# A change to a kernel

A Trainium2 kernel in raw Bass. Each change is traced through the code before it is run; then its result is given, and at the end why.

## The inputs

From the reference program:

~~~python
kernel_name = 'mk_xattn_ffn_d2_seqx_r8_8385d3'
~~~

The reference program's inputs, by name, type and shape:

~~~text
x: float32 [32, 128, 128]
ctx_1024: float32 [32, 128, 128]
L0_xattn_Wq1: float32 [16, 128, 8]
L0_xattn_bq1: float32 [16, 8]
L0_xattn_Wk1: float32 [16, 128, 8]
L0_xattn_bk1: float32 [16, 8]
L0_xattn_Wv1: float32 [16, 128, 8]
L0_xattn_bv1: float32 [16, 8]
L0_xattn_Wo1: float32 [128, 128]
L0_xattn_bo1: float32 [128]
L0_xattn_ln1_g: float32 [128]
L0_xattn_ln1_b: float32 [128]
L0_xattn_Wq2: float32 [16, 128, 8]
L0_xattn_bq2: float32 [16, 8]
L0_xattn_Wk2: float32 [16, 128, 8]
L0_xattn_bk2: float32 [16, 8]
L0_xattn_Wv2: float32 [16, 128, 8]
L0_xattn_bv2: float32 [16, 8]
L0_xattn_Wo2: float32 [128, 128]
L0_xattn_bo2: float32 [128]
L0_xattn_ln2_g: float32 [128]
L0_xattn_ln2_b: float32 [128]
L0_xattn_W_ff1: float32 [128, 256]
L0_xattn_b_ff1: float32 [256]
L0_xattn_W_ff2: float32 [256, 128]
L0_xattn_b_ff2: float32 [128]
L0_xattn_ln3_g: float32 [128]
L0_xattn_ln3_b: float32 [128]
L0_ffn_router_w: float32 [4, 128, 4]
L0_ffn_router_b: float32 [4, 4]
L0_ffn_ln_g: float32 [4, 4, 128]
L0_ffn_ln_b: float32 [4, 4, 128]
L0_ffn_w1: float32 [4, 4, 128, 512]
L0_ffn_b1: float32 [4, 4, 512]
L0_ffn_w2: float32 [4, 4, 512, 128]
L0_ffn_b2: float32 [4, 4, 128]
L1_xattn_Wk: float32 [128, 128]
L1_xattn_bk: float32 [128]
L1_xattn_Wq: float32 [128, 128]
L1_xattn_bq: float32 [128]
L1_xattn_Wv: float32 [128, 128]
L1_xattn_bv: float32 [128]
L1_xattn_Wo: float32 [128, 128]
L1_xattn_bo: float32 [128]
L1_ffn_gate_W: float32 [128, 8]
L1_ffn_W1: float32 [8, 128, 64]
L1_ffn_b1: float32 [8, 64]
L1_ffn_W2: float32 [8, 64, 128]
L1_ffn_b2: float32 [8, 128]
L1_ffn_Ws1: float32 [128, 64]
L1_ffn_bs1: float32 [64]
L1_ffn_Ws2: float32 [64, 128]
L1_ffn_bs2: float32 [128]
L1_ffn_route_scale: float32 []
~~~

## The kernel

This version passes the check below. Parts that the changes do not touch are left out, as marked.

~~~python
from contextlib import ExitStack
import numpy as np
import concourse.bass as bass
from concourse import mybir
F32 = mybir.dt.float32
F32R = mybir.dt.float32r
BF16 = mybir.dt.bfloat16
ALU = mybir.AluOpType
ACT = mybir.ActivationFunctionType
AX_X = mybir.AxisListType.X
P = 128
GB = 4
GT = GB * P
# ... lines 14 to 18 left out
C_ID, C_MQ, C_MK, C_ONE, C_HEAD = 0, P, 2 * P, 3 * P, 4 * P
# ... lines 20 to 22 left out
def Names(**things):
    return type("Names", (), things)
def some(value):
    return not isinstance(value, int) or value > 0
def held(eng, value):
    return value if isinstance(value, int) else eng.snap(value)
def group(t, g):
    return t[:, bass.ds(g * GB, GB), :]
def seq(t, g, b):
    return t[:, bass.ds(g * GB + b, 1), :]
def over_groups(eng, groups, body):
    body(0, 0, True, False)
    body(1, 1, False, False)
    with eng.Fori(0, (groups - 4) // 2) as i:
        body(2 * i + 2, 0, False, False)
        body(2 * i + 3, 1, False, False)
    body(groups - 2, 0, False, False)
    body(groups - 1, 1, False, True)
def ln_sems(sem, name):
    return Names(stats=sem(name + "_stats"), aggr=sem(name + "_aggr"), var=sem(name + "_var"),
                           root=sem(name + "_root"), norm=sem(name + "_norm"))
ROOT_STEPS = 11
MAGIC = float(0x5F3759DF)
def inverse_root(dve, s, n, t):
# ... lines 47 to 62 left out
def ln_stats(dve, s, src, t):
    for b in range(GB):
        ins = dve.bn_stats(t.st[:, b, :], src(b))
    ins.then_inc(s.stats, 1)
def ln_aggregate(dve, s, n, t):
# ... lines 68 to 80 left out
def ln_apply(dve, s, n, src, dst, t):
    dve.wait_ge(s.root, ROOT_STEPS * (n + 1))
    for b in range(GB):
        ins = dve.tensor_scalar(dst(b), src(b), t.mean[:, b:b + 1], t.rs[:, b:b + 1],
                                ALU.subtract, ALU.mult)
    ins.then_inc(s.norm, 1)
def ln_vector(dve, s, n, src, dst, t, wait_dst=None):
    ln_stats(dve, s, src, t)
    ln_aggregate(dve, s, n, t)
    inverse_root(dve, s, n, t)
    if wait_dst:
        wait_dst()
    ln_apply(dve, s, n, src, dst, t)
def diagonal(t, n, step, width):
    return bass.AP(tensor=t.tensor, offset=t.offset, ap=[list(t.ap[0]), [step, n], [1, width]])
def ln_tiles(sb, name):
    t = Names(st=sb(name + "_st", [P, GB, 6], F32), h=sb(name + "_h", [P, GB], mybir.dt.int32))
    t.sum, t.dif, t.dev, t.sq, t.mean, t.ve, t.v, t.y0, t.y1, t.y2, t.rs, t.a, t.b = (
# ... lines 99 to 105 stand in the diff
    U0 = G0 * UNITS
    S0 = G0 * GB
    C0 = (ph - 1) * NG
    LI0 = 0 if ph == 0 else NG
    SCALE = float(HD) ** -0.5
    R = HU * (HD + 1)
    with ExitStack() as ctx:
        def sb(name, shape, dt):
            return ctx.enter_context(nc.sbuf_tensor(f"{name}_{ph}", shape, dt))
# ... lines 115 to 134 left out
        OT = sb("OT", [P, GT], F32)
        Z = sb("Z", [P, GB, P], F32)
        Z2 = sb("Z2", [P, GB, P], F32)
# ... lines 138 to 143 stand in the diff
                eng.wait_ge(s.li.norm, LI0 + g + 1)
            else:
                eng.wait_ge(s.xs_ready, g + 1)
        def after_next(g):
            return not isinstance(g, int) or g + 2 < NG
# ... lines 149 to 152 left out
        block = ctx.enter_context(nc.Block())
        if cross:
            @block.sync
            def _(sp):
                def load(g, par, first, last):
                    if some(C0 + g - 1):
                        sp.wait_ge(s.c_transposed, C0 + g - 1)
                    sp.dma_start(CS[:, par, :, :], ctx_dram[bass.ds(g * GB, GB), :, :].rearrange(
                        "b s d -> s b d")).then_inc(s.c_loaded[par], 16)
                over_groups(sp, NG, load)
        @block.tensor
        def _(pe):
            def transpose_ctx(g, par):
                pe.wait_ge(s.c_loaded[par], 8 * (C0 + g - par) + 16)
                if some(G0 + g):
                    pe.wait_ge(s.v_ready, G0 + g)
                for b in range(GB):
                    ins = pe.transpose(MA[:, b * P:(b + 1) * P], CS[:, par, b, :], K.ident)
# ... lines 171 to 177 stand in the diff
                for b in range(GB):
                    ins = pe.transpose(MA[:, b * P:(b + 1) * P], XS[:, par, b, :], K.ident)
# ... lines 180 to 186 stand in the diff
                pe.wait_ge(s.q_ready, G0 + g + 1)
                pe.matmul(MA, W[:, 1, :], CT[:, par, :], start=True, stop=True).then_inc(s.k_done, 1)
# ... lines 189 to 208 left out
            def scores(g, par, u):
# ... lines 210 to 228 left out
            def weigh(g, par, u):
                b, half = u // 2, u % 2
                pe.wait_ge(s.exp_done, U0 + UNITS * g + u + 1)
                if half == 0:
                    pe.wait_ge(s.ve_ready, S0 + GB * g + b + 1)
                    if some(S0 + GB * g + b):
                        pe.wait_ge(s.on_ready, S0 + GB * g + b)
# ... lines 236 to 239 left out
            def turn_output(g, b):
                pe.wait_ge(s.os_ready, S0 + GB * g + b + 1)
                for half in range(2):
                    ins = pe.transpose(OB[:, 2 * P + half * R:2 * P + (half + 1) * R], OS[:, b % 2, half, :],
                                       K.ident[0:R, 0:R])
# ... lines 245 to 251 stand in the diff
                ins.then_inc(s.o_transposed, 1)
            def project_out(g):
                pe.wait_ge(s.ot_ready, G0 + g + 1)
                for b in range(GB):
# ... lines 256 to 261 stand in the diff
            project_q(0, 0, False)
            project_k(0, 0)
            project_v(0, 0)
            rounded_scores(0, 0, 0)
            def body(g, par, first, last):
                for u in range(UNITS):
# ... lines 268 to 280 left out
                        project_v(g + 1, 1 - par)
                    if u % 2 and (u >= 3 or not first):
# ... lines 283 to 291 stand in the diff
                        weigh(g - 1, 1 - par, UNITS - 1)
# ... lines 293 to 301 stand in the diff
                act.wait_ge(s.c_transposed, C0 + g + 1)
                if some(G0 + g - 1):
                    act.wait_ge(s.v_done, G0 + g - 1)
                act.activation(CT[:, par, :], MA, ACT.Copy).then_inc(s.ct_ready, 1)
            def xt_copy(g, par):
# ... lines 307 to 309 left out
                act.activation(XT[:, par, :], MA, ACT.Copy).then_inc(s.xt_ready, 1)
# ... lines 311 to 342 left out
            def os_copy(g, b):
# ... lines 344 to 347 left out
                act.activation(OS[:, b % 2, :, :], OB[0:R, 0:2 * P].rearrange("p (a q) -> p a q", a=2),
                               ACT.Copy).then_inc(s.os_ready, 1)
            def ot_copy(g):
                act.wait_ge(s.o_transposed, G0 + g + 1)
                if some(G0 + g):
                    act.wait_ge(s.z_done, G0 + g)
                act.activation(OT[:, :], MA, ACT.Copy).then_inc(s.ot_ready, 1)
            def exps(g, u):
                U = U0 + UNITS * g + u
                act.wait_ge(s.st_done, U + 1)
                if some(U - 1):
                    act.wait_ge(s.pv_done, U - 1)
# ... lines 360 to 365 stand in the diff
            xt_copy(0, 0)
            q_bias(0, 0)
# ... lines 368 to 370 left out
            def body(g, par, first, last):
                for u in range(UNITS):
# ... lines 373 to 376 left out
                    if u == 2 and not first:
                        ot_copy(g - 1)
                    if u == 4 and not last:
# ... lines 380 to 386 stand in the diff
                        os_copy(g - 1, GB - 1)
                    if u in (2, 4, 6):
                        os_copy(g, u // 2 - 1)
                    if u == 6 and not last:
                        q_heads(g + 1, 1 - par)
# ... lines 392 to 397 stand in the diff
                return lambda b: seq(X, g, b)
            def apply_input(g, par):
                if some(G0 + g - 1):
                    dve.wait_ge(s.x_transposed, G0 + g - 1)
                if ph == 0:
                    if some(g - 1):
                        dve.wait_ge(s.y_copied, g - 1)
                ln_apply(dve, s.li, LI0 + g, input_source(g), lambda b: XS[:, par, b:b + 1, :], tin)
            def values(g, par):
                dve.wait_ge(s.v_done, G0 + g + 1)
                if some(S0 + GB * (g - 1)):
                    dve.wait_ge(s.ve_ready, S0 + GB * (g - 1))
                dve.tensor_tensor(V[:, par, :, :], MA.rearrange("p (b d) -> p b d", b=GB),
                                  bv.unsqueeze(1).to_broadcast([P, GB, P]), ALU.add).then_inc(s.v_ready, 1)
# ... lines 412 to 418 left out
            def normalise(g, par, b):
# ... lines 420 to 424 left out
                if b == 0:
                    if some(G0 + g - 1):
                        dve.wait_ge(s.o_transposed, G0 + g - 1)
                dve.tensor_tensor(On[:, par, b, :].rearrange("p (h d) -> p h d", h=NH), o[:, :, 0:HD],
                                  rden[:, b % 2, :].unsqueeze(2).to_broadcast([P, NH, HD]),
                                  ALU.mult).then_inc(s.on_ready, 1)
            def read_output(g):
                dve.wait_ge(s.z_done, G0 + g + 1)
                if not norm_out:
                    if some(g):
# ... lines 435 to 447 stand in the diff
                ln_apply(dve, s.lo, G0 + g, lambda b: Z2[:, b, :], lambda b: Z3[:, b, :], tout)
            dve.memset(Kb[:, :, :, :].rearrange("p a r t -> p (a r t)"), 0.0).then_inc(s.zeroed, 1)
            if norm_in:
                for g in range(2):
                    ln_stats(dve, s.li, input_source(g), tin)
# ... lines 453 to 457 left out
            def body(g, par, first, last):
                for u in range(UNITS):
# ... lines 460 to 466 left out
                    if norm_in and after_next(g):
                        if u == 0:
                            ln_stats(dve, s.li, input_source(g + 2), tin)
                            ln_aggregate(dve, s.li, LI0 + g + 2, tin)
                        if u == 1:
                            inverse_root(dve, s.li, LI0 + g + 2, tin)
# ... lines 473 to 495 stand in the diff
                if ph == 1:
                    if some(G0 + g - 1):
                        pool.wait_ge(s.x_transposed, G0 + g - 1)
                    pool.tensor_copy(XS[:, par, :, :], group(Y, g)).then_inc(s.xs_ready, 1)
                if ph == 0:
                    pool.wait_ge(s.li.norm, LI0 + g + 1)
                    pool.tensor_copy(group(Y, g), XS[:, par, :, :]).then_inc(s.y_copied, 1)
            def spread(g, par, b):
                n = S0 + GB * g + b
                pool.wait_ge(s.v_ready, G0 + g + 1)
# ... lines 506 to 508 left out
                for half in range(2):
                    out = diagonal(ve[:, half, :], HU, R + HD + 1, HD)
# ... lines 511 to 523 stand in the diff
                    pool.tensor_tensor(group(Y, g), Z4[:, :, :], shift.unsqueeze(1).to_broadcast([P, GB, P]),
                                       ALU.add).then_inc(s.y_written, 1)
                else:
                    when = held(pool, G0 + g + 1)
                    pool.wait_ge(s.passed, 1)
                    pool.wait_ge(s.z_read, when)
                    pool.tensor_tensor(group(X, g), Z[:, :, :], group(X, g), ALU.add).then_inc(s.z_added, 1)
            pool.memset(Qb[:, :, :, :].rearrange("p a r t -> p (a r t)"), 0.0).then_inc(s.zeroed, 1)
            pool.memset(VE[:, :, :, :, :].rearrange("p a b h c -> p (a b h c)"), 0.0).then_inc(s.zeroed, 1)
            pool.wait_ge(s.zeroed, 3 * (ph + 1))
# ... lines 534 to 540 left out
            def body(g, par, first, last):
                spread(g, par, 1)
# ... lines 543 to 549 stand in the diff
                spread(g, par, 3)
# ... lines 551 to 664 stand in the diff
    le = L[:, :, :].unsqueeze(3).to_broadcast([P, GB, E, E])
    dve.tensor_tensor(T.gt[:, :, :, :], lj, le, ALU.is_gt).then_inc(s.select, 1)
    dve.tensor_tensor(T.ge[:, :, :, :], lj, le, ALU.is_ge).then_inc(s.select, 1)
    dve.wait_ge(s.select, k + 2)
    dve.tensor_tensor(T.ge2[:, :, :, :], T.ge[:, :, :, :],
                      tri.rearrange("p (o e j) -> p o e j", o=1, e=E).to_broadcast([P, GB, E, E]),
                      ALU.mult).then_inc(s.select, 1)
    dve.wait_ge(s.select, k + 3)
    dve.tensor_tensor(T.beat[:, :, :, :], T.gt[:, :, :, :], T.ge2[:, :, :, :], ALU.max).then_inc(s.select, 1)
    dve.wait_ge(s.select, k + 4)
    dve.tensor_reduce(T.rank[:, :, :], T.beat[:, :, :, :], AX_X, ALU.add).then_inc(s.select, 1)
    dve.wait_ge(s.select, k + 5)
    dve.tensor_scalar(T.sel[:, :, :], T.rank[:, :, :], 1.5, None, ALU.is_lt).then_inc(s.select, 1)
    dve.wait_ge(s.select, k + 6)
def select_tiles(sb, E):
    t = Names()
    t.gt, t.ge, t.ge2, t.beat = (sb(f"sel_{x}", [P, GB, E, E], F32) for x in ("gt", "ge", "ge2", "beat"))
    t.rank, t.sel = sb("sel_rank", [P, GB, E], F32), sb("sel_sel", [P, GB, E], F32)
    return t
def experts(nc, ps, s, NG, X, Y, D, K):
    NL, E, FC = D.NL, D.E, D.FC
    F = FC * P
    with ExitStack() as ctx:
        def sb(name, shape, dt):
            return ctx.enter_context(nc.sbuf_tensor("moe_" + name, shape, dt))
# ... lines 690 to 701 left out
        muS, muSb = sb("muS", [P, GB, E], F32), sb("muSb", [P, GB, E], F32)
# ... lines 703 to 709 stand in the diff
            for l in range(NL):
                over_groups(eng, NG, lambda g, par, first, last: body(l, g, par, last))
# ... lines 712 to 728 left out
        def _(pe):
# ... lines 730 to 747 left out
            def up(l, g, par, e):
# ... lines 749 to 761 left out
            def down(l, g, e):
                k = E * (NG * l + g) + e
                if some(k - 1):
                    pe.wait_ge(s.combined, k - 1)
                pe.wait_ge(s.gelu_done, FC * (k + 1))
                for b in range(GB):
                    for c in range(FC):
                        ins = pe.matmul(YB[:, e % 2, b * P:(b + 1) * P], HT[:, e % 2, c, b * P:(b + 1) * P],
                                        D.w2[:, l, e, c, :], start=c == 0, stop=c == FC - 1)
                ins.then_inc(s.y_done, 1)
# ... lines 772 to 781 left out
            def body(l, g, par, last):
                nxt = following(l, g, last)
                for e in range(E):
                    if e + 1 < E:
                        up(l, g, par, e + 1)
                    elif nxt:
                        up(*nxt, 1 - par, 0)
                    down(l, g, e)
                    if e == 0 and nxt:
                        transposes(*nxt, 1 - par)
                    if e == 1 and nxt:
                        router(*nxt, 1 - par)
            layers(pe, body)
        @block.scalar
        def _(act):
# ... lines 797 to 822 left out
            def body(l, g, par, last):
                nxt = following(l, g, last)
                for e in range(E):
                    if e + 1 < E:
                        gelu(l, g, e + 1)
                    elif nxt:
                        gelu(*nxt, 0)
                    if e == 0 and nxt:
                        high(*nxt, 1 - par)
                    if e == 2 and nxt:
                        tanh(*nxt)
            layers(act, body)
        @block.vector
# ... lines 836 to 848 stand in the diff
                if some(FC * E * (n - 1)):
# ... lines 850 to 852 left out
            def gates(l, g, par):
# ... lines 854 to 858 left out
                dve.tensor_tensor(Ls[:, :, :], RB[:, 0:GB * E].rearrange("p (b e) -> p b e", b=GB),
                                  sd[:, :].unsqueeze(2).to_broadcast([P, GB, E]), ALU.mult).then_inc(s.r_read, 1)
                dve.wait_ge(s.r_read, n + 1)
                dve.wait_ge(s.mu_ready, n + 1)
                dve.tensor_tensor(L[:, :, :], Ls[:, :, :], muSb[:, :, :], ALU.add).then_inc(s.logits, 1)
# ... lines 864 to 872 left out
            def gates_end(l, g, par):
# ... lines 874 to 883 left out
                dve.tensor_reduce(SG[:, par, :], G[:, par, :, :], AX_X, ALU.add).then_inc(s.gsum_ready, 1)
            def combine(l, g, par, e):
# ... lines 886 to 893 left out
                for b in range(GB):
                    ins = dve.scalar_tensor_tensor(
                        out=seq(Y, g, b) if e == E - 1 else ACC[:, par, b:b + 1, :],
# ... lines 897 to 908 stand in the diff
                nxt = following(l, g, last)
                for e in range(E):
                    if e == 0 and nxt:
                        norm(*nxt, 1 - par)
# ... lines 913 to 915 left out
                    if e == 1 and nxt:
# ... lines 917 to 922 stand in the diff
            def norm(l, g):
                n = NG * l + g
                pool.wait_ge(s.ln.root, ROOT_STEPS * (n + 1))
                if some(n):
                    pool.wait_ge(s.r_read, n)
                pool.tensor_tensor(sd[:, :], tl.v[:, :], tl.rs[:, :], ALU.mult).then_inc(s.sd_ready, 1)
# ... lines 929 to 940 left out
            def begin(l, g, par):
                n = NG * l + g
                pool.wait_ge(s.gsum_ready, n + 1)
                when = held(pool, E * (n - 1))
# ... lines 945 to 959 left out
            def add_to_stream(g):
                when = held(pool, E * ((NL - 1) * NG + g + 1))
# ... lines 962 to 980 left out
def last_experts(nc, ps, s, NG, X, D, K, out):
    E, H = D.E, D.H
    C = E * H // P
    HW = (C + 1) * P
    with ExitStack() as ctx:
        def sb(name, shape, dt):
            return ctx.enter_context(nc.sbuf_tensor("last_" + name, shape, dt))
# ... lines 988 to 996 left out
        sm, rsm = sb("sm", [P, GB], F32), sb("rsm", [P, GB], F32)
        XB = sb("XB", [P, 2, GB, P], F32)
        O = sb("O", [P, 2, GB, P], F32)
        tl, T = ln_tiles(sb, "t"), select_tiles(sb, E)
# ... lines 1001 to 1003 left out
        block = ctx.enter_context(nc.Block())
        @block.sync
        def _(sp):
            def body(g, par, first, last):
                sp.wait_ge(s.o_ready, g + 1)
                sp.dma_start(out[bass.ds(g * GB, GB), :, :].rearrange("b s d -> s b d"), O[:, par, :, :])\
                  .then_inc(s.stored[par], 16)
            over_groups(sp, NG, body)
            sp.wait_ge(s.stored[0], 16 * (NG // 2))
            sp.wait_ge(s.stored[1], 16 * (NG // 2))
        @block.tensor
        def _(pe):
# ... lines 1016 to 1031 left out
            def up(g, par):
# ... lines 1033 to 1056 left out
            def down(g, par):
# ... lines 1058 to 1074 left out
            def body(g, par, first, last):
                spread_gates(g, par)
                if not last:
                    up(g + 1, 1 - par)
                down(g, par)
                if after_next(g):
                    start(g + 2, par)
                if not last:
                    transpose_gates(g + 1)
                if after_next(g):
                    router(g + 2, par)
            over_groups(pe, NG, body)
        @block.scalar
        def _(act):
# ... lines 1089 to 1126 left out
            def body(g, par, first, last):
                if not last:
                    gelu(g + 1, 1 - par)
                if after_next(g):
                    high(g + 2, par)
                if not last:
                    gates(g + 1, 1 - par)
                if after_next(g):
                    expo(g + 2)
            over_groups(act, NG, body)
        @block.vector
        def _(dve):
            def norm(g, par):
                def free():
                    if some(g - 1):
                        dve.wait_ge(s.x_transposed, g - 1)
# ... lines 1143 to 1205 left out
            def body(g, par, first, last):
                apply(g, par)
                if after_next(g):
                    norm(g + 2, par)
                if not last:
                    gates(g + 1)
                result(g, par)
                if after_next(g):
                    low(g + 2, par)
                if not last:
                    split_gates(g + 1, 1 - par)
            over_groups(dve, NG, body)
        @block.gpsimd
        def _(pool):
            def body(g, par, first, last):
                when = held(pool, g - 1)
                pool.wait_ge(s.passed, 1)
                if some(when):
                    pool.wait_ge(s.o_ready, when)
                pool.tensor_tensor(XB[:, par, :, :], group(X, g), D.bs2.unsqueeze(1).to_broadcast([P, GB, P]),
                                   ALU.add).then_inc(s.xb_ready, 1)
# ... lines 1227 to 1234 stand in the diff
LAST_SEMS = ("w_high w_split x_transposed xh_ready xl_ready r_done ex_ready ex_read sig_ready score_ready select "
             "ss_ready sm_ready rsm_ready gate_ready g_transposed gt_ready gl_ready g_spread gated h_done gelu_done "
             "y_done xb_ready o_ready")
ROWS = ["bv0", "bo0", "bv1", "bo1", "bv2", "bo2", "g1", "s1", "g2", "s2", "g3", "s3", "b_ff2", "bs2"]
COLS = [("bq", 3), ("bk", 3), ("b_ff1", 2), ("scale", 1)]
def build(nc, A, dims):
    NB, NL, E0, FC0, E1, H1 = dims
    NG = NB // GB
    with ExitStack() as ctx:
        def sb(name, shape, dt=F32):
            return ctx.enter_context(nc.sbuf_tensor(name, shape, dt))
        def sem(name):
            return ctx.enter_context(nc.semaphore(name))
        def sems(prefix, names):
            return Names(**{n: sem(prefix + n) for n in names.split()})
        X, Y = sb("X", [P, NB, P]), sb("Y", [P, NB, P])
# ... lines 1251 to 1255 left out
        wf1, wf2 = sb("wf1", [P, 2 * P]), sb("wf2", [P, 2, P])
        mrw, mrb = sb("mrw", [P, NL, E0]), sb("mrb", [P, NL * E0])
        mcol = sb("mcol", [P, (2 + FC0) * NL * E0])
        lw1, lw2, lws2 = sb("lw1", [P, E1 * H1 + P]), sb("lw2", [P, E1 * H1 // P, P]), sb("lws2", [P, P])
        lgw, lb1, lb2 = sb("lgw", [P, E1]), sb("lb1", [P, E1 * H1 // P + 1]), sb("lb2", [P, P])
# ... lines 1261 to 1276 stand in the diff
        for n, k in COLS:
            col[n] = cols[:, at:at + k]
            at += k
        NE = NL * E0
        K = Names(
            ident=const[:, C_ID:C_ID + P], ones=const[:, C_ONE:C_ONE + P], head=const[:, C_HEAD:C_HEAD + 4],
# ... lines 1283 to 1287 left out
        with nc.Block() as block:
            @block.sync
            def _(sp):
                loads = [(const, A.const), (X, A.x.rearrange("b s d -> s b d")), (wa, A.wa), (rows, A.rows),
                         (cols, A.cols), (wf1, A.wf1), (wf2, A.wf2)]
                for dst, src in loads:
                    sp.dma_start(dst[:], src).then_inc(early, 16)
                for dst, src in small:
                    sp.dma_start(dst[:], src).then_inc(later, 16)
            @block.vector
            def _(dve):
                dve.wait_ge(early, 16 * 7)
                dve.tensor_copy(cb[:, :], const[:, 0:3 * P]).then_inc(cast, 1)
                dve.wait_ge(cast, 1)
# ... lines 1302 to 1308 stand in the diff
                mw1, mw2, mb2 = (large.enter_context(nc.sbuf_tensor(n, list(w.shape), F32))
                                 for n, w in (("mw1", A.mw1), ("mw2", A.mw2), ("mb2", A.mb2)))
                with nc.Block() as block:
                    @block.sync
# ... lines 1313 to 1322 stand in the diff
                    shift=mcol[:, NE:2 * NE], b1=mcol[:, 2 * NE:], b2=mb2), K)
        last_experts(nc, ps, sl, NG, X, Names(
            E=E1, H=H1, w1=lw1[:, :], w2=lw2, ws2=lws2[:, :], gw=lgw[:, :], b1=lb1, b2=lb2[:, :],
            bs2=row["bs2"], scale=col["scale"], spread=const[:, C_END:]), K, A.out)
# ... lines 1327 to 1338 left out
def kernel(**inputs):
    import concourse.bacc as _bacc
    from concourse.bass_utils import run_bass_kernel_spmd as _run
    I = {k: np.asarray(v) for k, v in inputs.items()}
    x = I["x"]
    NB = x.shape[0]
    NL, E0, _, F0 = I["L0_ffn_w1"].shape
    FC0 = F0 // P
    E1, _, H1 = I["L1_ffn_W1"].shape
# ... lines 1348 to 1384 left out
    A = Names(**{k: nc.dram_tensor(k + "_d", v.shape, F32, kind="ExternalInput").ap()
                           for k, v in arrays.items()})
    A.out = nc.dram_tensor("out_d", x.shape, F32, kind="ExternalOutput").ap()
# ... lines 1388 to 1390 left out
~~~

## The check

Each version is built for the chip and then run in the instruction-level simulator with its race detector on. The run must end, and the outputs must be finite and agree with the reference within bounds. A version can fail by a data race, a semaphore race, a deadlock, NaN or inf, wrong values, a read of memory that it has not written, or a refusal by the build. The simulator fills memory that was never written with NaN and refuses most reads of bytes that still belong to an earlier tile. The race detector takes semaphore waits and drains, with what follows from them, as order. Queue order serves between TensorE's matmuls and transposes, except in the row-tile case below; on another engine it does not order a compute instruction's write after an earlier compute instruction's read, whatever the distance. It also counts as data races, when nothing orders them, two engines on one PSUM bank and 32-partition quadrant, reads included; two matmuls from different row tiles of one tiling mode into one bank and quadrant; and two Pool instructions in which different Q7 cores both read or both write the same 16 partitions, the cores being counted from each operand's start partition. A wait on an engine's compute instruction covers its earlier compute instructions. Most reads of SBUF or PSUM bytes last written under another tensor's name are refused, padding included.

## Change 1, to the kernel above

~~~diff
--- before.py
+++ after.py
@@ -99,7 +99,7 @@
         sb(f"{name}_{x}", [P, GB], F32)
         for x in ("sum", "dif", "dev", "sq", "mean", "ve", "v", "y0", "y1", "y2", "rs", "a", "b"))
     return t
-def attention(nc, ps, s, ph, NG, X, Y, W, bq, bk, bv, bo, gain, shift, ctx_dram, K, causal):
+def attention(nc, ps, s, ph, NG, X, Y, W, bq, bk, bv, bo, gain, shift, ctx_dram, K, causal, ff=None):
     cross = ctx_dram is not None
     norm_in, norm_out = ph != 1, ph != 2
     G0 = ph * NG
@@ -138,6 +138,12 @@
         Z3 = sb("Z3", [P, GB, P], F32)
         Z4 = sb("Z4", [P, GB, P], F32)
         tin, tout = ln_tiles(sb, "ti"), ln_tiles(sb, "to")
+        if ff:
+            YS = sb("YS", [P, 2, GB, P], F32)
+            YT = sb("YT", [P, GT], F32)
+            RT = sb("RT", [P, 2, GT], F32)
+            F, F2, F3, F4, F5 = (sb(n, [P, GB, P], F32) for n in ("F", "F2", "F3", "F4", "F5"))
+            tff = ln_tiles(sb, "tf")
         SA, ST, MA, OB = ps[:, 0:2, :], ps[:, 2:6, :], ps[:, 6, :], ps[:, 7, :]
         def wait_source(eng, g):
             if norm_in:
@@ -171,7 +177,9 @@
                 ins.then_inc(s.c_transposed, 1)
             def transpose_x(g, par):
                 wait_source(pe, g)
-                if cross:
+                if ff and some(g - 2):
+                    pe.wait_ge(s.yt_ready, g - 2)
+                elif cross:
                     pe.wait_ge(s.ct_ready, C0 + g + 1)
                 elif some(G0 + g):
                     pe.wait_ge(s.v_ready, G0 + g)
@@ -180,7 +188,9 @@
                 ins.then_inc(s.x_transposed, 1)
             def project_q(g, par, after_out):
                 pe.wait_ge(s.xt_ready, G0 + g + 1)
-                if after_out:
+                if ff and some(g - 2):
+                    pe.wait_ge(s.f_read, g - 2)
+                elif after_out:
                     pe.wait_ge(s.z_read, G0 + g - 1)
                 pe.matmul(MA, W[:, 0, :], XT[:, par, :], start=True, stop=True).then_inc(s.q_done, 1)
             def project_k(g, par):
@@ -245,7 +255,9 @@
                 ins.then_inc(s.ob_turned, 1)
             def transpose_out(g, par, next_x):
                 pe.wait_ge(s.on_ready, GB * (G0 + g + 1))
-                if next_x:
+                if ff and some(g):
+                    pe.wait_ge(s.relu, 2 * g - 1)
+                elif next_x:
                     pe.wait_ge(s.xt_ready, G0 + g + 3)
                 for b in range(GB):
                     ins = pe.transpose(MA[:, b * P:(b + 1) * P], On[:, par, b, :], K.ident)
@@ -256,6 +268,23 @@
                     ins = pe.matmul(MA[:, b * P:(b + 1) * P], OT[:, b * P:(b + 1) * P], W[:, 3, :],
                                     start=True, stop=True)
                 ins.then_inc(s.z_done, 1)
+            def ff_turn(f, par, bank_read, count):
+                pe.wait_ge(s.ys_ready, f + 1)
+                pe.wait_ge(bank_read, count)
+                for b in range(GB):
+                    ins = pe.transpose(MA[:, b * P:(b + 1) * P], YS[:, par, b, :], K.ident)
+                ins.then_inc(s.y_turned, 1)
+            def ff_up(f, c, bank_read, count):
+                pe.wait_ge(s.yt_ready, f + 1)
+                pe.wait_ge(bank_read, count)
+                pe.matmul(MA, ff.w1[:, c * P:(c + 1) * P], YT[:, :], start=True, stop=True).then_inc(s.up, 1)
+            def ff_down(f):
+                pe.wait_ge(s.relu, 2 * f + 2)
+                for b in range(GB):
+                    for c in range(2):
+                        ins = pe.matmul(MA[:, b * P:(b + 1) * P], RT[:, c, b * P:(b + 1) * P], ff.w2[:, c, :],
+                                        start=c == 0, stop=c == 1)
+                ins.then_inc(s.down, 1)
             if cross:
                 transpose_ctx(0, 0)
             transpose_x(0, 0)
@@ -283,9 +312,24 @@
                         turn_output(*sequence_before(g, u))
                     if u == 2 and not first:
                         transpose_out(g - 1, 1 - par, not last)
-                    if u == 3 and not first:
+                    feed = ff and some(g - 1)
+                    if u == 3 and feed:
+                        ff_up(g - 2, 1, s.z_read, G0 + g)
+                    scores(g, par, u)
+                    if u == 0 and feed:
+                        if last:
+                            ff_turn(g - 2, par, s.v_ready, G0 + g + 1)
+                        else:
+                            ff_turn(g - 2, par, s.ct_ready, C0 + g + 2)
+                    if u == 1 and feed:
+                        if last:
+                            ff_up(g - 2, 0, s.yt_ready, g - 1)
+                        else:
+                            ff_up(g - 2, 0, s.xt_ready, G0 + g + 2)
+                    if u == 2 and not first:
                         project_out(g - 1)
-                    scores(g, par, u)
+                    if u == 3 and feed:
+                        ff_down(g - 2)
                     if u > 0:
                         weigh(g, par, u - 1)
                     elif not first:
@@ -293,9 +337,21 @@
             over_groups(pe, NG, body)
             weigh(NG - 1, 1, UNITS - 1)
             turn_output(NG - 1, GB - 1)
-            pe.wait_ge(s.z_read, G0 + NG - 1)
+            if ff:
+                pe.wait_ge(s.f_read, NG - 2)
+            else:
+                pe.wait_ge(s.z_read, G0 + NG - 1)
             transpose_out(NG - 1, 1, False)
             project_out(NG - 1)
+            if ff:
+                for f in (NG - 2, NG - 1):
+                    if f == NG - 2:
+                        ff_turn(f, f % 2, s.z_read, G0 + NG)
+                    else:
+                        ff_turn(f, f % 2, s.f_read, f)
+                    ff_up(f, 0, s.yt_ready, f + 1)
+                    ff_up(f, 1, s.relu, 2 * f + 1)
+                    ff_down(f)
         @block.scalar
         def _(act):
             def ct_copy(g, par):
@@ -360,6 +416,16 @@
                 act.activation(PT[:, u % 2, :, :].rearrange("p h q -> p (h q)"),
                                ST[:, 2 * (u % 2):2 * (u % 2) + 2, :].rearrange("p a n -> p (a n)"),
                                ACT.Exp, scale=SCALE).then_inc(s.exp_done, 1)
+            def yt_copy(f):
+                act.wait_ge(s.y_turned, f + 1)
+                if some(f):
+                    act.wait_ge(s.up, 2 * f)
+                act.activation(YT[:, :], MA, ACT.Copy).then_inc(s.yt_ready, 1)
+            def relu(f, c):
+                act.wait_ge(s.up, 2 * f + c + 1)
+                if some(f):
+                    act.wait_ge(s.down, f)
+                act.activation(RT[:, c, :], MA, ACT.Relu, bias=ff.b1[:, c:c + 1]).then_inc(s.relu, 1)
             act.wait_ge(s.zeroed, 3 * (ph + 1))
             if cross:
                 ct_copy(0, 0)
@@ -380,7 +446,14 @@
                         q_bias(g + 1, 1 - par)
                     if u == 5 and not last:
                         k_bias(g + 1, 1 - par)
+                    feed = ff and some(g - 1)
+                    if u == 3 and feed:
+                        relu(g - 2, 1)
                     exps(g, u)
+                    if u == 0 and feed:
+                        yt_copy(g - 2)
+                    if u == 1 and feed:
+                        relu(g - 2, 0)
                     if u == 5 and not last:
                         k_heads(g + 1, 1 - par)
                     if u == 0 and not first:
@@ -392,6 +465,11 @@
             over_groups(act, NG, body)
             os_copy(NG - 1, GB - 1)
             ot_copy(NG - 1)
+            if ff:
+                for f in (NG - 2, NG - 1):
+                    yt_copy(f)
+                    relu(f, 0)
+                    relu(f, 1)
         @block.vector
         def _(dve):
             def input_source(g):
@@ -435,13 +513,26 @@
                         dve.wait_ge(s.z_added, g)
                 dve.tensor_tensor(Z[:, :, :], MA.rearrange("p (b d) -> p b d", b=GB),
                                   bo.unsqueeze(1).to_broadcast([P, GB, P]), ALU.add).then_inc(s.z_read, 1)
-                if norm_out:
-                    if ph == 0:
-                        dve.wait_ge(s.y_copied, g + 1)
-                    dve.wait_ge(s.z_read, G0 + g + 1)
-                    dve.tensor_tensor(Z2[:, :, :], Z[:, :, :], group(Y, g), ALU.add).then_inc(s.z_summed, 1)
-                    dve.wait_ge(s.z_summed, G0 + g + 1)
-                    ln_stats(dve, s.lo, lambda b: Z2[:, b, :], tout)
+            def add_residual(g):
+                if ph == 0:
+                    dve.wait_ge(s.y_copied, g + 1)
+                dve.wait_ge(s.z_read, G0 + g + 1)
+                dve.tensor_tensor(Z2[:, :, :], Z[:, :, :], group(Y, g), ALU.add).then_inc(s.z_summed, 1)
+                dve.wait_ge(s.z_summed, G0 + g + 1)
+                ln_stats(dve, s.lo, lambda b: Z2[:, b, :], tout)
+            def ff_read(f):
+                dve.wait_ge(s.down, f + 1)
+                dve.tensor_tensor(F[:, :, :], MA.rearrange("p (b d) -> p b d", b=GB),
+                                  ff.b2.unsqueeze(1).to_broadcast([P, GB, P]), ALU.add).then_inc(s.f_read, 1)
+            def ff_residual(f, par):
+                dve.wait_ge(s.f_read, f + 1)
+                dve.tensor_tensor(F2[:, :, :], F[:, :, :], YS[:, par, :, :], ALU.add).then_inc(s.f_summed, 1)
+                dve.wait_ge(s.f_summed, f + 1)
+                ln_stats(dve, s.lf, lambda b: F2[:, b, :], tff)
+            def ff_apply(f):
+                if some(f):
+                    dve.wait_ge(s.f_scaled, f)
+                ln_apply(dve, s.lf, f, lambda b: F2[:, b, :], lambda b: F3[:, b, :], tff)
             def apply_output(g):
                 if some(G0 + g):
                     dve.wait_ge(s.z_scaled, G0 + g)
@@ -473,23 +564,43 @@
                         if u == 2:
                             apply_input(g + 2, par)
                     if not first:
+                        if u == 2:
+                            read_output(g - 1)
+                        if u == 3 and norm_out:
+                            add_residual(g - 1)
+                        if u == 4 and norm_out:
+                            ln_aggregate(dve, s.lo, G0 + g - 1, tout)
+                        if u == 5 and norm_out:
+                            inverse_root(dve, s.lo, G0 + g - 1, tout)
+                    if u == 6 and not last:
+                        values(g + 1, 1 - par)
+                    if u == 6 and norm_out and not first:
+                        apply_output(g - 1)
+                    if ff and some(g - 1):
                         if u == 3:
-                            read_output(g - 1)
-                        if u == 5 and norm_out:
-                            ln_aggregate(dve, s.lo, G0 + g - 1, tout)
-                        if u == 6 and norm_out:
-                            inverse_root(dve, s.lo, G0 + g - 1, tout)
-                        if u == 7 and norm_out:
-                            apply_output(g - 1)
-                    if u == 7 and not last:
-                        values(g + 1, 1 - par)
+                            ff_read(g - 2)
+                        if u == 4:
+                            ff_residual(g - 2, par)
+                        if u == 6:
+                            ln_aggregate(dve, s.lf, g - 2, tff)
+                        if u == 7:
+                            inverse_root(dve, s.lf, g - 2, tff)
+                            ff_apply(g - 2)
             over_groups(dve, NG, body)
             normalise(NG - 1, 1, GB - 1)
             read_output(NG - 1)
             if norm_out:
+                add_residual(NG - 1)
                 ln_aggregate(dve, s.lo, G0 + NG - 1, tout)
                 inverse_root(dve, s.lo, G0 + NG - 1, tout)
                 apply_output(NG - 1)
+            if ff:
+                for f in (NG - 2, NG - 1):
+                    ff_read(f)
+                    ff_residual(f, f % 2)
+                    ln_aggregate(dve, s.lf, f, tff)
+                    inverse_root(dve, s.lf, f, tff)
+                    ff_apply(f)
         @block.gpsimd
         def _(pool):
             def source(g, par):
@@ -511,13 +622,39 @@
                     ins = pool.tensor_tensor(out, V[:, par, b, half * 64:half * 64 + 64].rearrange(
                         "p (h d) -> p h d", h=HU), K.ones[:, 0:64].rearrange("p (h d) -> p h d", h=HU), ALU.mult)
                 ins.then_inc(s.ve_ready, 1)
-            def output(g):
+            def ff_output(f):
+                pool.wait_ge(s.lf.norm, f + 1)
+                if some(f):
+                    pool.wait_ge(s.f_shifted, f)
+                pool.tensor_tensor(F4[:, :, :], F3[:, :, :], ff.gain.unsqueeze(1).to_broadcast([P, GB, P]),
+                                   ALU.mult).then_inc(s.f_scaled, 1)
+                pool.wait_ge(s.f_scaled, f + 1)
+                if some(f):
+                    pool.wait_ge(s.f_added, f)
+                pool.tensor_tensor(F5[:, :, :], F4[:, :, :], ff.shift.unsqueeze(1).to_broadcast([P, GB, P]),
+                                   ALU.add).then_inc(s.f_shifted, 1)
+                when = held(pool, f + 1)
+                pool.wait_ge(s.passed, 1)
+                pool.wait_ge(s.f_shifted, when)
+                pool.tensor_tensor(group(X, f), F5[:, :, :], group(X, f), ALU.add).then_inc(s.f_added, 1)
+            def output(g, par):
                 if norm_out:
-                    if some(G0 + g):
+                    if ff:
+                        if some(g):
+                            pool.wait_ge(s.ys_ready, g)
+                    elif some(G0 + g):
                         pool.wait_ge(s.y_written, G0 + g)
                     pool.wait_ge(s.lo.norm, G0 + g + 1)
                     pool.tensor_tensor(Z4[:, :, :], Z3[:, :, :], gain.unsqueeze(1).to_broadcast([P, GB, P]),
                                        ALU.mult).then_inc(s.z_scaled, 1)
+                    if ff:
+                        pool.wait_ge(s.z_scaled, G0 + g + 1)
+                        if some(g - 1):
+                            pool.wait_ge(s.f_summed, g - 1)
+                        pool.tensor_tensor(YS[:, par, :, :], Z4[:, :, :],
+                                           shift.unsqueeze(1).to_broadcast([P, GB, P]), ALU.add)\
+                            .then_inc(s.ys_ready, 1)
+                        return
                     when = held(pool, G0 + g + 1)
                     pool.wait_ge(s.passed, 1)
                     pool.wait_ge(s.z_scaled, when)
@@ -543,7 +680,7 @@
                 if ph == 1 and after_next(g):
                     source(g + 2, par)
                 if not norm_out and not first:
-                    output(g - 1)
+                    output(g - 1, 1 - par)
                 spread(g, par, 2)
                 if ph == 0 and after_next(g):
                     source(g + 2, par)
@@ -551,114 +688,14 @@
                 if not last:
                     spread(g + 1, 1 - par, 0)
                 if norm_out and not first:
-                    output(g - 1)
+                    output(g - 1, 1 - par)
+                if ff and some(g - 1):
+                    ff_output(g - 2)
             over_groups(pool, NG, body)
-            output(NG - 1)
-def feed_forward(nc, ps, s, NG, X, Y, W1, W2, b1, b2, gain, shift, K):
-    with ExitStack() as ctx:
-        def sb(name, shape, dt):
-            return ctx.enter_context(nc.sbuf_tensor("ff_" + name, shape, dt))
-        YS = sb("YS", [P, 2, GB, P], F32)
-        YT = sb("YT", [P, 2, GT], F32)
-        RT = sb("RT", [P, 2, 2, GT], F32)
-        Z = sb("Z", [P, 2, GB, P], F32)
-        Z2 = sb("Z2", [P, 2, GB, P], F32)
-        Z3 = sb("Z3", [P, GB, P], F32)
-        Z4 = sb("Z4", [P, GB, P], F32)
-        Z5 = sb("Z5", [P, GB, P], F32)
-        t1, t2 = ln_tiles(sb, "t1"), ln_tiles(sb, "t2")
-        block = ctx.enter_context(nc.Block())
-        @block.tensor
-        def _(pe):
-            def up(g, par):
-                pe.wait_ge(s.ys, g + 1)
-                if some(g - 1):
-                    pe.wait_ge(s.yt, g - 1)
-                for b in range(GB):
-                    ins = pe.transpose(ps[:, par, b * P:(b + 1) * P], YS[:, par, b, :], K.ident)
-                ins.then_inc(s.yT, 1)
-                pe.wait_ge(s.yt, g + 1)
-                if some(g):
-                    pe.wait_ge(s.relu, g)
-                for c in range(2):
-                    ins = pe.matmul(ps[:, 2 + c, :], W1[:, c * P:(c + 1) * P], YT[:, par, :], start=True, stop=True)
-                ins.then_inc(s.up, 1)
-            def down(g, par):
-                pe.wait_ge(s.relu, g + 1)
-                if some(g - 1):
-                    pe.wait_ge(s.z, g - 1)
-                for b in range(GB):
-                    for c in range(2):
-                        ins = pe.matmul(ps[:, 4 + par, b * P:(b + 1) * P], RT[:, par, c, b * P:(b + 1) * P],
-                                        W2[:, c, :], start=c == 0, stop=c == 1)
-                ins.then_inc(s.down, 1)
-            def body(g, par, first, last):
-                if not last:
-                    up(g + 1, 1 - par)
-                down(g, par)
-            up(0, 0)
-            over_groups(pe, NG, body)
-        @block.scalar
-        def _(act):
-            def body(g, par, first, last):
-                act.wait_ge(s.yT, g + 1)
-                if some(g - 1):
-                    act.wait_ge(s.up, g - 1)
-                act.activation(YT[:, par, :], ps[:, par, :], ACT.Copy).then_inc(s.yt, 1)
-                act.wait_ge(s.up, g + 1)
-                if some(g - 1):
-                    act.wait_ge(s.down, g - 1)
-                for c in range(2):
-                    ins = act.activation(RT[:, par, c, :], ps[:, 2 + c, :], ACT.Relu, bias=b1[:, c:c + 1])
-                ins.then_inc(s.relu, 1)
-            over_groups(act, NG, body)
-        @block.vector
-        def _(dve):
-            def read(g, par):
-                dve.wait_ge(s.down, g + 1)
-                if some(g - 1):
-                    dve.wait_ge(s.zadd, g - 1)
-                dve.tensor_tensor(Z[:, par, :, :], ps[:, 4 + par, :].rearrange("p (b d) -> p b d", b=GB),
-                                  b2.unsqueeze(1).to_broadcast([P, GB, P]), ALU.add).then_inc(s.z, 1)
-            def body(g, par, first, last):
-                read(g, par)
-                dve.wait_ge(s.zadd, g + 1)
-                def free():
-                    if some(g):
-                        dve.wait_ge(s.zscale, g)
-                ln_vector(dve, s.l1, g, lambda b: Z2[:, par, b, :], lambda b: Z3[:, b, :], t1, free)
-                dve.wait_ge(s.xadd, g + 1)
-                ln_vector(dve, s.l2, g, lambda b: seq(X, g, b), lambda b: seq(Y, g, b), t2)
-            over_groups(dve, NG, body)
-        @block.gpsimd
-        def _(pool):
-            def stage(g, par):
-                if some(g - 1):
-                    pool.wait_ge(s.yT, g - 1)
-                pool.tensor_copy(YS[:, par, :, :], group(Y, g)).then_inc(s.ys, 1)
-            def body(g, par, first, last):
-                if not last:
-                    stage(g + 1, 1 - par)
-                when = held(pool, g + 1)
-                pool.wait_ge(s.passed, 1)
-                pool.wait_ge(s.z, when)
-                pool.tensor_tensor(Z2[:, par, :, :], Z[:, par, :, :], group(Y, g), ALU.add).then_inc(s.zadd, 1)
-                pool.wait_ge(s.l1.norm, g + 1)
-                if some(g):
-                    pool.wait_ge(s.zshift, g)
-                pool.tensor_tensor(Z4[:, :, :], Z3[:, :, :], gain.unsqueeze(1).to_broadcast([P, GB, P]),
-                                   ALU.mult).then_inc(s.zscale, 1)
-                pool.wait_ge(s.zscale, g + 1)
-                if some(g):
-                    pool.wait_ge(s.xadd, g)
-                pool.tensor_tensor(Z5[:, :, :], Z4[:, :, :], shift.unsqueeze(1).to_broadcast([P, GB, P]),
-                                   ALU.add).then_inc(s.zshift, 1)
-                when = held(pool, g + 1)
-                pool.wait_ge(s.passed, 1)
-                pool.wait_ge(s.zshift, when)
-                pool.tensor_tensor(group(X, g), Z5[:, :, :], group(X, g), ALU.add).then_inc(s.xadd, 1)
-            stage(0, 0)
-            over_groups(pool, NG, body)
+            output(NG - 1, 1)
+            if ff:
+                ff_output(NG - 2)
+                ff_output(NG - 1)
 def select_two(dve, s, n, E, L, T, tri):
     k = 6 * n
     lj = L[:, :, :].unsqueeze(2).to_broadcast([P, GB, E, E])
@@ -703,7 +740,7 @@
         Ls, L = sb("Ls", [P, GB, E], F32), sb("L", [P, GB, E], F32)
         SL, S2 = sb("SL", [P, GB, E], F32), sb("S2", [P, GB], F32)
         Dl, TH, HG = (sb(x, [P, GB, E], F32) for x in ("Dl", "TH", "HG"))
-        tl, T = ln_tiles(sb, "t"), select_tiles(sb, E)
+        tl, t0, T = ln_tiles(sb, "t"), ln_tiles(sb, "t0"), select_tiles(sb, E)
         HB, YB, TP, RB = ps[:, 0:4, :], ps[:, 4:6, :], ps[:, 6, :], ps[:, 7, :]
         block = ctx.enter_context(nc.Block())
         def layers(eng, body):
@@ -836,13 +873,19 @@
         def _(dve):
             def norm(l, g, par):
                 n = NG * l + g
-                if l:
+                if not l:
+                    when = held(dve, g + 1)
+                    dve.wait_ge(s.passed, 1)
+                    dve.wait_ge(s.l0.norm, when)
+                else:
                     if some(E * (n - NG + 1)):
                         dve.wait_ge(s.combined, E * (n - NG + 1))
                 def free():
                     if some(n - 1):
                         dve.wait_ge(s.x_transposed, n - 1)
                 ln_vector(dve, s.ln, n, lambda b: seq(Y, g, b), lambda b: XS[:, par, b:b + 1, :], tl, free)
+            def first_norm(g):
+                ln_vector(dve, s.l0, g, lambda b: seq(X, g, b), lambda b: seq(Y, g, b), t0)
             def low(l, g, par):
                 n = NG * l + g
                 dve.wait_ge(s.xh_ready, n + 1)
@@ -897,12 +940,14 @@
                         in0=YB[:, e % 2, b * P:(b + 1) * P].unsqueeze(1), scalar=G[:, par, b, e:e + 1],
                         in1=ACC[:, par, b:b + 1, :], op0=ALU.mult, op1=ALU.add)
                 ins.then_inc(s.combined, 1)
+            first_norm(0)
             prepare(dve, 0)
             dve.wait_ge(s.fold_done, 1)
             dve.tensor_tensor(B1[:, :], RB[:, 0:NL * E * FC], D.b1, ALU.add).then_inc(s.fold_read, 1)
             dve.tensor_copy(RS[:, :], TP[:, 0:NL * E]).then_inc(s.fold_read, 1)
             norm(0, 0, 0)
             low(0, 0, 0)
+            first_norm(1)
             gates(0, 0, 0)
             gates_end(0, 0, 0)
             def body(l, g, par, last):
@@ -917,6 +962,8 @@
                         gates(*nxt, 1 - par)
                     if e == 2 and nxt:
                         gates_end(*nxt, 1 - par)
+                    if e == 2 and l == 0 and (not isinstance(g, int) or g + 2 < NG):
+                        first_norm(g + 2)
             layers(dve, body)
         @block.gpsimd
         def _(pool):
@@ -1227,8 +1274,8 @@
             over_groups(pool, NG, body)
 ATT_SEMS = ("zeroed c_transposed ct_ready x_transposed xt_ready q_done q_ready qx_ready k_done k_ready kx_ready "
             "v_done v_ready ve_ready sa_done max_done st_done exp_done pv_done os_ready ob_turned rden_ready "
-            "on_ready o_transposed ot_ready z_done z_read z_summed z_added z_scaled y_written y_copied xs_ready")
-FF_SEMS = "ys yT yt up relu down z zadd zscale zshift xadd"
+            "on_ready o_transposed ot_ready z_done z_read z_summed z_added z_scaled y_written y_copied xs_ready "
+            "ys_ready y_turned yt_ready up relu down f_read f_summed f_scaled f_shifted f_added")
 MOE_SEMS = ("w_scaled w_high w_split fold_done fold_read x_transposed xh_ready xl_ready r_done r_read sd_ready "
             "mus_ready mu_ready logits select sel_logits sel_sum delta_ready th_ready th_read gate_ready "
             "gsum_ready acc_step b2_scaled combined h_done gelu_done y_done x_added")
@@ -1261,16 +1308,14 @@
         ps = ctx.enter_context(nc.psum_tensor("ps", [P, 8, 512], F32))
         early, later, cast = sem("early"), sem("later"), sem("cast")
         sa = sems("a_", ATT_SEMS)
-        sa.li, sa.lo = ln_sems(sem, "a_li"), ln_sems(sem, "a_lo")
+        sa.li, sa.lo, sa.lf = ln_sems(sem, "a_li"), ln_sems(sem, "a_lo"), ln_sems(sem, "a_lf")
         sa.c_loaded = [sem("a_c_loaded0"), sem("a_c_loaded1")]
-        sf = sems("f_", FF_SEMS)
-        sf.l1, sf.l2 = ln_sems(sem, "f_l1"), ln_sems(sem, "f_l2")
         sm = sems("m_", MOE_SEMS)
-        sm.ln = ln_sems(sem, "m_ln")
+        sm.ln, sm.l0 = ln_sems(sem, "m_ln"), ln_sems(sem, "m_l0")
         sl = sems("l_", LAST_SEMS)
         sl.ln = ln_sems(sem, "l_ln")
         sl.stored = [sem("l_stored0"), sem("l_stored1")]
-        for s in (sa, sa.li, sa.lo, sf, sf.l1, sf.l2, sm, sm.ln, sl, sl.ln):
+        for s in (sa, sa.li, sa.lo, sa.lf, sm, sm.ln, sm.l0, sl, sl.ln):
             s.passed = cast
         row = {n: rows[:, i, :] for i, n in enumerate(ROWS)}
         col, at = {}, 0
@@ -1302,7 +1347,9 @@
         for ph in range(3):
             attention(nc, ps, sa, ph, NG, X, Y, wa[:, ph, :, :], col["bq"][:, ph:ph + 1],
                       col["bk"][:, ph:ph + 1], row[f"bv{ph}"], row[f"bo{ph}"],
-                      row[f"g{ph + 1}"], row[f"s{ph + 1}"], A.ctx if ph else None, K, ph == 0)
+                      row[f"g{ph + 1}"], row[f"s{ph + 1}"], A.ctx if ph else None, K, ph == 0,
+                      Names(w1=wf1, w2=wf2, b1=col["b_ff1"], b2=row["b_ff2"], gain=row["g3"], shift=row["s3"])
+                      if ph == 1 else None)
             if ph != 1:
                 continue
             with ExitStack() as large:
@@ -1313,10 +1360,6 @@
                     def _(sp):
                         for dst, src in ((mw1, A.mw1), (mw2, A.mw2), (mb2, A.mb2)):
                             sp.dma_start(dst[:], src).then_inc(later, 16)
-                feed_forward(nc, ps, sf, NG, X, Y, wf1, wf2, col["b_ff1"], row["b_ff2"], row["g3"], row["s3"], K)
-                with nc.Block() as block:
-                    @block.sync
-                    def _(sp):
                         sp.wait_ge(later, 16 * (len(small) + 3))
                 experts(nc, ps, sm, NG, X, Y, Names(
                     NL=NL, E=E0, FC=FC0, w1=mw1, w2=mw2, rw=mrw[:, :, :], rb=mrb, gain=mcol[:, 0:NE],
~~~

### Trace

1. The diff, hunk by hunk.
   - `attention` gains `ff`. With it come the SBUF tensors YS (two slots), YT, RT, F to F5 and the `tff` tiles.
   - PE: `transpose_x`, `project_q` and `transpose_out` get new waits under `ff` (`yt_ready`, `f_read`, `relu`). `ff_turn`, `ff_up` and `ff_down` write bank 6 (MA). `project_out` moves from u=3 to u=2, after the scores. A tail handles f = NG-2 and NG-1.
   - ACT: `yt_copy` and `relu`, in the body and in the tail.
   - DVE: `read_output` is split and moved one unit earlier, and `values` moves from u=7 to u=6. `ff_read`, `ff_residual` and `ff_apply` are added.
   - Pool: `ff_output` is added; `output` takes `par` and writes YS under `ff`.
   - `feed_forward` and its semaphores are removed. Eleven names join ATT_SEMS, and `lf` and `l0` replace `l1` and `l2`.
   - `experts` gains `first_norm`, which writes Y from X.
   - The calls pass `ff` only for ph 1, and the wait on `later` joins the large loads.

2. Semaphores and space. FF_SEMS had 11 names and two layer-norm sets went; 11 names and two sets came, so the count is unchanged. Per partition, YS takes 4096 bytes, YT 2048, RT 4096 and F to F5 10240, in phase 1 only, before `large` is entered. The total cannot be formed from the printed lines.

3. `some` and the feed condition. `feed = ff and some(g - 1)` is true from g=2, so body(g) handles f = g-2, and bodies 2 to NG-1 cover f = 0 to NG-3. Loop expressions count as true, and in the loop g is at least 2. For ph 0 and 2, `ff` is None and the old branches run. This closes.

4. MA in a middle body, g=4 (f=2). Lines 268 to 280 are left out; the wait constants show the order transpose_ctx(5), transpose_x(5), then the rest.
   - `ff_turn(2)` waits `ct_ready >= C0+6`, which is ctx 5 copied out.
   - `transpose_x(5)` waits `yt_ready >= 3`, which is f=2 copied.
   - `ff_up(2, 0)` waits `xt_ready >= G0+6`, which is x 5 copied.
   - `transpose_out(3)` waits `relu >= 5`. Earlier f=0 and f=1 give 4, and `relu(2, 0)` gives 5. It is already reachable, since ACT runs it after `exps(4, 1)`.
   - `project_out(3)` waits for `ot_ready`; `ff_up(2, 1)` waits `z_read >= G0+4`, the read of output 3.
   - `ff_down(2)` waits `relu >= 6`; `project_q(5)` waits `f_read >= 3`.
   Each write of the bank follows the read of its previous content, so no bank conflict appears here.

5. First trips. In body 1, `transpose_out(0)` has `some(0)` false and takes `next_x`, waiting `xt_ready >= G0+3`. `transpose_x(2)` and `project_q(2)` likewise keep the old waits, and `feed` is false. Body 2 feeds f=0: `transpose_out(1)` waits `relu >= 1`, given by `relu(0, 0)`. This agrees.

6. Last body, g = NG-1, f = NG-3. `ff_turn` waits `v_ready >= G0+NG`, the last values read; `ff_up(f, 0)` waits `yt_ready >= NG-2`. `transpose_out(NG-2)` waits `relu >= 2(NG-2)-1 = 2NG-5`; `relu(NG-3, 0)` brings the count to 2(NG-3)+1 = 2NG-5. Good. `relu(NG-3, 1)` brings it to 2NG-4, after which `ff_down(NG-3)` runs.

7. The PE tail. It waits `pe.wait_ge(s.f_read, NG - 2)`, which is f=NG-3 read out, reachable. Then comes `transpose_out(NG - 1, 1, False)`. Does the new branch suit a call outside the body? It reads `if ff and some(g): pe.wait_ge(s.relu, 2 * g - 1)` with g = NG-1, an int above 0, so the wait is for 2(NG-1)-1 = 2NG-3. By step 6 the bodies leave `relu` at 2NG-4, one short. With NG=8, for example, the bodies finish f=0 to 5, giving 12, and the wait asks for 13.

8. Who could make the missing increment? It would be `relu(NG-2, 0)`. On ACT that call stands in the tail loop, behind `os_copy(NG - 1, GB - 1)` and `ot_copy(NG - 1)`. `ot_copy` opens with `act.wait_ge(s.o_transposed, G0 + g + 1)`, that is G0+NG, and that increment is at the end of the very `transpose_out(NG-1)` that is blocked. Besides, `relu(NG-2, 0)` waits on `up`, from `ff_up(NG-2, 0)`, which PE issues still later. Only `relu` increments `s.relu`, and phase 0 makes no increment to offset the count. PE and ACT wait on each other, on any schedule.

9. DVE and Pool buffers. F is rewritten by `ff_read(f)` after DVE itself waited on `f_summed` for f-1. F2's rewrite follows a wait on `f_read >= f+1`, a later DVE instruction than `ff_apply(f-1)`, so the earlier read is covered. F3 waits on `f_scaled`. F4 is covered by `f_shifted >= f` and F5 by `f_added >= f`. YS slot reuse for g waits `f_summed >= g-1`, which is f=g-2; that follows `down`, hence the transpose of the same slot. These close.

10. The moved reads on DVE. `read_output(g-1)` at u=2 needs `project_out`, now issued at u=2 after `scores(g, par, 2)`, and the ACT copy `ot_copy`, issued before `exps` at u=2. `ff_read` at u=3 needs `relu(f, 1)`, issued before `exps` at u=3, which needs `z_read` from u=2. No cycle is seen. `values` at u=6 depends on where `project_v` stands, which is left out.

11. Experts. `first_norm(g)` writes Y for group g before `norm(0, g)`, which waits `l0.norm >= g+1`. Group 0 and 1 come before the loop and g+2 at e=2 of layer 0, one body before use. The X it reads is finished by `f_added` in the earlier block. No fault seen.

12. Weighing. The new ring of waits on MA is consistent in all bodies. `transpose_out`'s threshold, however, assumes that f = g-1 is in progress when output g is turned. At the tail call f = NG-2 has not begun, so the count stops at 2NG-4 against a wait of 2NG-3. This is certain on every schedule, and no earlier fault was found. The forecast is a deadlock at the end of phase 1, with PE on `relu`, ACT on `o_transposed` and DVE on `z_done`.

Verdict before the run: it deadlocks (chance of passing: 3 in 100).

### Result

The version deadlocked.

~~~text
DeadlockException: Deadlock detected!
simulate(): machine quiescent with 42 timeline(s) still parked — deadlock:
  core 0 I-5413: parked on SemWait { wait: SyncWait { sync_type: semaphore, id: 140, ant_name: Some("a_relu"), wait_mode: sem_ge_imm, wait_value: Some(13), wait_reg: None }, receive_overhead_ns: 29 }
  core 0 I-6078: parked on SemWait { wait: SyncWait { sync_type: semaphore, id: 126, ant_name: Some("a_o_transposed"), wait_mode: sem_ge_imm, wait_value: Some(16), wait_reg: None }, receive_overhead_ns: 4 }
  core 0 I-7035: parked on SemWait { wait: SyncWait { sync_type: semaphore, id: 128, ant_name: Some("a_z_done"), wait_mode: sem_ge_imm, wait_value: Some(16), wait_reg: None }, receive_overhead_ns: 7 }
[cut]
~~~

## Why change 1 failed

Another version passed the same check. Against the failing version:

~~~diff
--- before.py
+++ after.py
@@ -255,7 +255,7 @@
                 ins.then_inc(s.ob_turned, 1)
             def transpose_out(g, par, next_x):
                 pe.wait_ge(s.on_ready, GB * (G0 + g + 1))
-                if ff and some(g):
+                if ff and some(g) and not (isinstance(g, int) and g == NG - 1):
                     pe.wait_ge(s.relu, 2 * g - 1)
                 elif next_x:
                     pe.wait_ge(s.xt_ready, G0 + g + 3)
~~~

The fault is the wait that `transpose_out` makes when the tail calls it as `transpose_out(NG - 1, 1, False)`: `if ff and some(g): pe.wait_ge(s.relu, 2 * g - 1)`. The message's 13 equals 2·7 − 1, so NG is 8. The bodies run `relu` for f = 0 to 5, two increments each, which gives 12. The thirteenth is `relu(6, 0)`, in ACT's tail behind `ot_copy(NG - 1)`. That call waits `o_transposed` at G0 + g + 1 = 8 + 7 + 1 = 16, and the sixteenth increment ends the blocked `transpose_out`. `relu(6, 0)` also needs `up` from PE code after the block. DVE waits `z_done` at 16 in `read_output(NG - 1)`. I-5413, I-6078 and I-7035 are likely these PE, ACT and DVE waits.

The repair adds `and not (isinstance(g, int) and g == NG - 1)`. The tail call then takes neither branch, `next_x` being False. This is a cure: the tail's `pe.wait_ge(s.f_read, NG - 2)` already orders the write of MA after the read of f = 5, and body calls keep their wait.

The deciding rule comes from the code: a wait needs an increment that does not depend on it. A chip would hang too (not run there); the Trainium skill's page on debugging hangs names unsatisfiable semaphore waits as a cause.

The trace in hindsight. The forecast was right. Step 7 decided it: the tail asks for 2NG-3 where the bodies leave 2NG-4, and the 13 of its example with NG=8 is the wait value that the message shows. Step 8 closed the ring through `ot_copy`, matching the parked `a_o_transposed` at 16, and step 12 named the third wait, `z_done`. Steps 4 and 10 rested partly on left-out lines: the order of the transposes in the PE body and the place of `project_v`. The failing run reached the tail, and the repaired version passed with the bodies' waits unchanged, which settles the doubt about a cycle there. No second fault was named.

To carry over. When a function called in a pipelined body gains a wait on a semaphore count, recount that threshold for its call in the tail, where the stage that supplies the increment may be issued only after the waiting call.
